# A change to a kernel

A Trainium2 kernel in Tile. Each change is traced through the code before it is run; then its result is given, and at the end why.

## The inputs

From the reference program:

~~~python
kernel_name = 'mk_decoder_postln_d4_seqx_r8_a9c818'
~~~

The reference program's inputs, by name, type and shape:

~~~text
x: float32 [16, 64, 128]
ctx_1024: float32 [16, 64, 128]
mask_BxSx1_ff1: float32 [16, 64, 1]
mask_BxS2_bk0: bool [16, 64]
mask_SxS2_bk1: bool [64, 64]
mask_Bx1xSxS2_ik1: int32 [16, 1, 64, 64]
L0_attn_Wq_w: float32 [128, 128]
L0_attn_Wq_b: float32 [128]
L0_attn_Wk_w: float32 [128, 128]
L0_attn_Wk_b: float32 [128]
L0_attn_Wv_w: float32 [128, 128]
L0_attn_Wv_b: float32 [128]
L0_attn_Wo_w: float32 [128, 128]
L0_attn_Wo_b: float32 [128]
L0_attn_Ww_w: float32 [16, 128]
L0_attn_Ww_b: float32 [16]
L0_attn_Wr_w: float32 [16, 128]
L0_attn_Wr_b: float32 [16]
L0_xattn_WQ: float32 [128, 128]
L0_xattn_bQ: float32 [128]
L0_xattn_WK: float32 [128, 128]
L0_xattn_bK: float32 [128]
L0_xattn_WV: float32 [128, 128]
L0_xattn_bV: float32 [128]
L0_xattn_WO: float32 [128, 128]
L0_xattn_bO: float32 [128]
L0_ffn_wqkv: float32 [2, 128, 1536]
L0_ffn_q_scale: float32 [2, 64]
L0_ffn_k_scale: float32 [2, 64]
L0_ffn_wo: float32 [2, 512, 128]
L0_ffn_ln_g: float32 [2, 128]
L0_ffn_ln_b: float32 [2, 128]
L0_ffn_w1: float32 [2, 128, 682]
L0_ffn_b1: float32 [2, 682]
L0_ffn_w2: float32 [2, 341, 128]
L0_ffn_b2: float32 [2, 128]
L1_attn_W_qkv: float32 [384, 128]
L1_xattn_Wq: float32 [128, 128]
L1_xattn_bq: float32 [128]
L1_xattn_Wk: float32 [128, 128]
L1_xattn_bk: float32 [128]
L1_xattn_Wv: float32 [128, 128]
L1_xattn_bv: float32 [128]
L1_xattn_Wo: float32 [128, 128]
L1_xattn_bo: float32 [128]
L1_ffn_scores: float32 [512, 8]
L1_ffn_expert_weights: float32 [512, 2]
L1_ffn_top_experts: int32 [512, 2]
L1_ffn_w1: float32 [128, 1024]
L1_ffn_w2: float32 [1024, 128]
L2_attn_W_in: float32 [128, 128]
L2_attn_b_in: float32 [128]
L2_attn_W_out: float32 [128, 128]
L2_attn_b_out: float32 [128]
L2_attn_decay: float32 []
L2_attn_mix: float32 []
L2_xattn_Wqkv: float32 [128, 384]
L2_xattn_bqkv: float32 [384]
L2_xattn_Wo: float32 [128, 128]
L2_xattn_bo: float32 [128]
L2_ffn_w_router: float32 [16, 128]
L2_ffn_gate_up_proj: float32 [16, 128, 512]
L2_ffn_down_proj: float32 [16, 256, 128]
L2_ffn_w_gate: float32 [256, 128]
L2_ffn_w_up: float32 [256, 128]
L2_ffn_w_down: float32 [128, 256]
L3_attn_W_q: float32 [128, 128]
L3_attn_W_k: float32 [128, 128]
L3_attn_W_v: float32 [128, 128]
L3_attn_W_o: float32 [128, 128]
L3_attn_b_o: float32 [128]
L3_attn_rel_emb: float32 [511, 8]
L3_xattn_Wq: float32 [128, 128]
L3_xattn_Wk: float32 [128, 128]
L3_xattn_Wv: float32 [128, 128]
L3_xattn_Wo: float32 [128, 128]
L3_ffn_Wg: float32 [8, 128]
L3_ffn_W1: float32 [8, 128, 512]
L3_ffn_b1: float32 [8, 512]
L3_ffn_W2: float32 [8, 512, 128]
L3_ffn_b2: float32 [8, 128]
~~~

## The kernel

This version passes the check below. Parts that the changes do not touch are left out, as marked.

~~~python
from contextlib import ExitStack
import numpy as np
import concourse.bacc as bacc
import concourse.bass as bass
import concourse.tile as tile
from concourse import mybir
from concourse._compat import with_exitstack
from concourse.bass_utils import run_bass_kernel_spmd
F32 = mybir.dt.float32
BF16 = mybir.dt.bfloat16
I32 = mybir.dt.int32
U8 = mybir.dt.uint8
AF = mybir.ActivationFunctionType
ALU = mybir.AluOpType
AX = mybir.AxisListType
PSUM = bass.MemoryType.PSUM
DRAM = bass.MemoryType.DRAM
P = 128
B, S, D = 16, 64, 128
N = B * S
HALF = 512
# ... lines 22 to 28 left out
        self.pool, self.shape, self.dtype, self.named = pool, shape, dtype, named
        self.name, self.real = named["name"], None
    def get(self):
        if self.real is None:
            self.real = self.pool.real().tile(self.shape, self.dtype, **self.named)
        return self.real
# ... lines 35 to 39 left out
    def __init__(self, room, at=None, ops=()):
# ... lines 41 to 43 left out
        self.at = at
# ... lines 45 to 57 left out
    def rearrange(self, pattern, **sizes):
        if self.done():
            return self.get().rearrange(pattern, **sizes)
        left, right = [
            [g.split() for g in side.replace("(", "|").replace(")", "|").split("|")]
            for side in pattern.split("->")
        ]
        groups = []
        for k, names in enumerate(left):
            groups += [names] if k % 2 else [[n] for n in names]
        dims = {}
        for names, size in zip(groups, self.at.shape):
            known = int(np.prod([sizes[n] for n in names if n in sizes]))
            free = [n for n in names if n not in sizes]
            for n in names:
                dims[n] = sizes.get(n)
            if free:
                dims[free[0]] = size // known
        flat = [n for names in groups for n in names]
        a = self.at.reshape([dims[n] for n in flat])
        out, order = [], []
        for k, names in enumerate(right):
            for g in [names] if k % 2 else [[n] for n in names]:
                out.append(int(np.prod([dims[n] for n in g])))
                order += g
        a = a.transpose([flat.index(n) for n in order]).reshape(out)
        return View(self.room, a, self.ops + (("rearrange", (pattern,), sizes),))
    def unsqueeze(self, axis):
        if self.done():
            return self.get().unsqueeze(axis)
        return View(self.room, np.expand_dims(self.at, axis), self.ops + (("unsqueeze", (axis,), {}),))
    def to_broadcast(self, shape):
        if self.done():
            return self.get().to_broadcast(shape)
        return View(
            self.room, np.broadcast_to(self.at, shape), self.ops + (("to_broadcast", (shape,), {}),)
        )
    def get(self):
        t = self.room.get()
        for name, args, named in self.ops:
            t = getattr(t, name)(*args, **named)
        return t
    def box(self):
        cols = int(np.prod(self.room.shape[1:]))
        low, high = int(self.at.flat[0]), int(self.at[tuple(n - 1 for n in self.at.shape)])
        last = self.at[(0,) + tuple(n - 1 for n in self.at.shape[1:])]
        return self.room.name, (low // cols, high // cols + 1, low % cols, int(last) % cols + 1)
class Pool:
    def __init__(self, script, name, bufs, open_now=None):
        self.script, self.name, self.bufs, self.now = script, name, bufs, open_now
    def real(self):
        return self.now
    def tile(self, shape, dtype, **named):
        kind = ((self.name, named.get("tag") or named["name"]), named.get("bufs") or self.bufs)
        if self.script.on:
            self.script.rooms[named["name"]] = kind
            return View(Room(self, shape, dtype, named))
        t = self.now.tile(shape, dtype, **named)
        self.script.rooms[t.tensor.name] = kind
        return t
# ... lines 118 to 124 left out
    return bass.IndirectOffsetOnAxis(ap=ap, axis=0)
# ... lines 126 to 142 left out
def _box(a):
# ... lines 144 to 148 left out
    if t is None:
        return None
    if not hasattr(a, "ap"):
        a = a[:]
    ap = [tuple(x) for x in a.ap]
    shape = [n for _, n in ap]
    if isinstance(t, bass.DRamTensorHandle):
        return None if t.name.startswith("in_") else (t.name, (0, 1, 0, 1), shape, a.dtype)
    row = ap[0][0] or 1
# ... lines 158 to 164 stand in the diff
        self.outs, self.ins = [], []
        self.then = named.pop("then", None)
        for k, a in enumerate(args):
# ... lines 168 to 170 left out
    def note(self, a, out):
        if isinstance(a, Late):
            self.note(a.view, out)
            if a.choice is not None:
# ... lines 175 to 191 left out
    def cost(self):
# ... lines 193 to 195 left out
        if self.engine == "tensor":
# ... lines 197 to 199 left out
            rows, width = still[2][0], int(np.prod(self.outs[0][2][1:]))
            cols = self.outs[0][2][0]
# ... lines 202 to 214 left out
        if ALU.pow in self.args or ALU.pow in self.named.values():
            return 0.4 + 0.155 * n
        if self.method == "tensor_scalar":
            return 0.25 + 0.9e-3 * n
        return 0.06 + (2.4e-3 if ALU.add in self.args else 2.05e-3) * n
class Watched:
    def __init__(self, engine, name, script):
        self._engine, self._name, self._script = engine, name, script
    def __getattr__(self, method):
        def call(*args, **named):
            if self._script.on:
# ... lines 226 to 231 stand in the diff
        return call
class Machine:
    def __init__(self, nc, script):
        self._nc = nc
        for e in ("tensor", "vector", "scalar", "gpsimd", "sync"):
            setattr(self, e, Watched(getattr(nc, e), e, script))
    def __getattr__(self, name):
        return getattr(self._nc, name)
class Node:
    def __init__(self, engine, first):
        self.engine, self.first, self.items = engine, first, []
        self.before, self.after, self.tiles = {}, [], {}
        self.cost, self.level, self.table, self.lead = 0.0, 0.0, None, 0.0
class Script:
    def __init__(self, tc):
# ... lines 247 to 252 stand in the diff
    def mark(self):
        self.marks.add(len(self.ops))
    def step(self, call, after, before, passed=()):
        self.steps.append((len(self.ops), call, set(after), set(before), passed))
    def in_bank(self, name):
        return name in self.rooms and self.rooms[name][0][0] == "pp"
    def pool_of(self, name):
        return self.rooms[name][0][0] if name in self.rooms else None
    def nodes(self):
        nodes, last, steps = [], {}, list(self.steps)
        walls = []
        for at, op in enumerate(self.ops):
            while steps and steps[0][0] <= at:
                _, call, ends, begins, passed = steps.pop(0)
# ... lines 267 to 292 left out
            for write, (name, box, *_) in sides:
                bank = self.in_bank(name)
# ... lines 295 to 318 left out
    def hold_rooms(self, nodes):
# ... lines 320 to 327 left out
        for tag, tiles in by_tag.items():
# ... lines 329 to 331 left out
            for old, new in zip(tiles, tiles[bufs:]):
                for u in users[new]:
                    if any(x in users[new] for x in u.before):
                        continue
                    for x in users[old]:
                        if x is not u:
                            u.before[x] = max(u.before.get(x, 0.0), 0.1 if x.engine != u.engine else 0.0)
        return {t: u for t, u in users.items() if self.in_bank(t)}
    def order(self, nodes):
        users = self.hold_rooms(nodes)
        for n in nodes:
            for b in n.before:
                b.after.append(n)
        for n in reversed(nodes):
            n.level = n.cost + max([a.level + a.before[n] for a in n.after] or [0.0])
# ... lines 347 to 353 stand in the diff
            opens.setdefault(u[0], []).append(t)
            waits.setdefault(u[0], set()).update(
                b for c in u for b in c.before if b.first < u[0].first
# ... lines 357 to 362 left out
        for n in nodes:
            free.setdefault(n.engine, 0.0)
            waiting.setdefault(n.engine, [])
            if not left[n]:
                waiting[n.engine].append(n)
# ... lines 368 to 381 left out
        while len(order) < len(nodes):
# ... lines 383 to 417 left out
            for a in n.after:
                left[a] -= 1
                ready[a] = max(ready[a], n.end + a.before[n])
                if not left[a]:
                    waiting[a.engine].append(a)
        return order
    def play(self):
        nodes = self.nodes()
        order = self.order(nodes)
        self.on = False
# ... lines 428 to 442 left out
class Kernel:
    def __init__(self, ctx, tc, dram, where):
        self.ctx, self.tc, self.dram, self.where = ctx, tc, dram, where
        self.script = Script(tc)
        self.nc = Machine(tc.nc, self.script)
        nc = self.nc
        self.keep = ctx.enter_context(tc.tile_pool(name="keep", bufs=1))
        self.xp = Pool(self.script, "xp", 2, ctx.enter_context(tc.tile_pool(name="xp", bufs=2)))
        self.lnp = Pool(self.script, "lnp", 2, ctx.enter_context(tc.tile_pool(name="lnp", bufs=2)))
        self.scratch = ctx.enter_context(tc.tile_pool(name="scratch", bufs=1, space=DRAM))
        self.tiles = {}
        self.local = ExitStack()
        self.lbp = Pool(
            self.script, "lbp", 2,
            self.local.enter_context(tc.tile_pool(name="lbp", bufs=2, side="right")),
        )
# ... lines 459 to 477 stand in the diff
                out=xt,
                in_=dram["x"][h * HALF : (h + 1) * HALF, :].rearrange("(a p) d -> p a d", p=P),
            )
            self.xt.append(xt)
        wide = dram["wide"]
        self.wide = self.keep.tile([P, wide.shape[1]], F32, tag="wide", name="wide")
        nc.sync.dma_start(
# ... lines 485 to 491 stand in the diff
        nc.gpsimd.memset(self.minus, -0.5)
        self.rows_in, self.rows_out = {}, {}
        for tag in ("sw", "tt"):
# ... lines 495 to 500 left out
        self.before = self.keep.tile([P, P], BF16, tag="before", name="before")
# ... lines 502 to 504 left out
    def load_small(self):
        nc, dram, keep = self.nc, self.dram, self.keep
        src = dram["mask_f"]
# ... lines 508 to 513 left out
        kp, am = dram["mask_kp"], dram["mask_am"]
        words = S // 4
        self.kp = self.lap.tile([P, 8, words], I32, tag="kp", name="kp")
        self.am = self.lap.tile([P, 2 * words], I32, tag="am", name="am")
        self.kt = self.lap.tile([P, 2], I32, tag="kt", name="kt")
        nc.sync.dma_start(out=self.kt, in_=dram["mask_kt"])
        for j in range(2):
            rows = slice(64 * j, 64 * j + 64)
# ... lines 522 to 527 left out
        for i, name in enumerate(("decay", "mix")):
            src = dram[name]
# ... lines 530 to 533 left out
    def load(self, *packs):
        for pack in packs:
            src = self.dram[pack]
            if pack in ("w0", "early", "w1", "w2", "local"):
                t = (self.lap if pack in ("w0", "early") else self.lbp).tile([P, src.shape[1]], F32, tag=pack, name=pack, bufs=1)
            else:
                pool = self.keep
                if pack in ("w9", "w10", "wt"):
                    pool = self.late
                elif pack in ("w5", "w7"):
                    pool = self.moe["sw"]
                t = pool.tile(
                    [P, src.shape[1]], F32, tag=pack, name=pack
                )
            self.nc.sync.dma_start(out=t, in_=src)
            self.tiles[pack] = t
    def g(self, name):
        pack, at, width = self.where[name]
        return self.tiles[pack][:, at : at + width]
# ... lines 553 to 727 stand in the diff
        nc.sync.dma_start(out=rest, in_=src.rearrange("a b -> (a b)").rearrange("(p n) -> p n", n=n))
        part = self.keep.tile([P, 3, n], BF16, tag=f"{tag}_part", name=f"{tag}_part")
        for i in range(3):
            nc.vector.tensor_copy(part[:, i, :], rest)
            if i < 2:
                nc.vector.tensor_tensor(rest, rest, part[:, i, :], ALU.subtract)
        mem = self.scratch.tile([3, width], BF16, tag=f"{tag}_mem", name=f"{tag}_mem")
        nc.sync.dma_start(out=mem.rearrange("c (p n) -> p c n", n=n), in_=part)
        return mem
    def pick(self, hot, left, falling, mx, cut, E, tag):
# ... lines 738 to 742 left out
        first = cut(4)
        nc.vector.tensor_reduce(first, eq, AX.X, ALU.max)
        nc.vector.tensor_tensor(hot, eq, first.unsqueeze(2).to_broadcast([P, 4, E]), ALU.is_equal)
    def route(self, h, tag, E, top, wr):
        nc, wp = self.nc, self.wp
        nm, K = f"{tag}{h}", 4 * top
        x, xt = self.x[h], self.xt[h]
        room = wp.tile([P, 1024], F32, tag=f"q4{h}", name=f"{nm}_small", bufs=1)
        at = [0]
# ... lines 752 to 756 left out
        ps = self.bank([P, 4, E], f"{nm}_pl")
# ... lines 758 to 777 left out
        pp = self.bank([P, 5, E], f"{nm}_pp")
        nc.tensor.matmul(pp, self.before, every, start=True, stop=False)
# ... lines 780 to 808 left out
        nc.vector.tensor_tensor_scan(end, self.g("one")[:, 0:E], nt, 0.0, ALU.mult, ALU.add)
# ... lines 810 to 854 left out
        nc.vector.tensor_scalar(values[:, 0, :, :], mine, self.g("row"), None, ALU.mult)
# ... lines 856 to 861 left out
        T = 7 if fixed else 15
# ... lines 863 to 895 left out
        nc, wp, nm = self.nc, self.wp, f"{tag}{h}"
        u0, k = units[0], len(units)
        rows = wp.tile([P, 2, D], F32, tag=f"ao{h}", name=f"{nm}_rows{u0}")
# ... lines 899 to 907 left out
            nc.tensor.transpose(pr[:, a, 0:n], rows[0:n, a, :], self.g("ident")[0:n, 0:n])
# ... lines 909 to 912 left out
        group, tc = f"{tag}{h}_back", self.tc
# ... lines 914 to 933 left out
        nc, wp, tag, E = self.nc, self.wp, "sw", 16
        nm, x, xt = f"sw{h}", self.x[h], self.xt[h]
        owner, index, _, _ = yield from self.route(h, tag, E, 1, "sw_wr")
# ... lines 937 to 949 left out
        ps = self.bank([P, 4, D], f"{nm}_ps")
        for i in range(4):
            self.group(ps[:, i, :], [(hid[:, f, bass.ts(i, P)], dn[:, f, :]) for f in range(2)])
        base = self.lnp.tile([P, 4, D], F32, tag=f"base{h}", name=f"base_{nm}", bufs=1)
# ... lines 954 to 957 left out
        ident = self.g("ident")
# ... lines 959 to 1026 left out
        stats = self.stats_of(h, nm)
# ... lines 1028 to 1033 left out
        nc, wp, tag, E = self.nc, self.wp, "tt", 8
# ... lines 1035 to 1042 left out
        w1, w2 = self.tt_w1, self.tt_w2.rearrange("p e c m -> p (e c m)")
# ... lines 1044 to 1074 left out
        stats = self.stats_of(h, nm)
# ... lines 1076 to 1092 left out
        nc, dram = self.nc, self.dram
# ... lines 1094 to 1105 left out
        nc, dram = self.nc, self.dram
        self.tt_w1 = self.moe["tt"].tile([P, 8 * HALF], F32, tag="w1", name="tt_w1")
        self.tt_w2 = self.moe["tt"].tile([P, 8, 4, D], F32, tag="w2", name="tt_w2")
# ... lines 1109 to 1117 left out
        self.tt_b1s = self.moe["tt"].tile([3, 8 * HALF], BF16, tag="b1", name="tt_b1s")
        self.tt_b2s = self.moe["tt"].tile([3, 8 * D], BF16, tag="b2", name="tt_b2s")
        nc.sync.dma_start(out=self.tt_b1s, in_=self.tt_b1)
        nc.sync.dma_start(out=self.tt_b2s, in_=self.tt_b2)
    def open_work(self):
        tc = self.tc
        self.stage = ExitStack()
        enter = self.stage.enter_context
        self.wp = Pool(self.script, "wp", 2, enter(tc.tile_pool(name="wp", bufs=2)))
        self.pp = Pool(self.script, "pp", 1, enter(tc.tile_pool(name="pp", bufs=1, space=PSUM)))
# ... lines 1128 to 1130 left out
            self.tc.tile_pool(name=f"moe_{name}", bufs=1, side="right")
# ... lines 1132 to 1134 left out
    def bank(self, shape, name, tag="t", bufs=2):
        return self.pp.tile(shape, F32, tag=tag, name=name, bufs=bufs)
    def two(self, name):
        return self.pp.tile([P, 2, HALF], F32, tag="s", name=name, bufs=3)
# ... lines 1139 to 1149 left out
        self.script.lead = 0.0
# ... lines 1151 to 1163 left out
        hs = self.wp.tile([P, 8, S], F32, tag=f"hs{h}", name=name, bufs=1)
# ... lines 1165 to 1170 left out
        ps = self.bank([P, HALF], name)
        for i in range(4):
            self.nc.tensor.transpose(ps[:, bass.ts(i, P)], src[:, i, :], self.g("ident"))
        return ps
    def norm(self, h, y, stats, tag):
        nc = self.nc
        st, mv, rstd = stats
# ... lines 1178 to 1180 left out
        xt = self.xp.tile([P, 4, D], F32, tag=f"xt{h}", name=f"xt_{tag}{h}")
# ... lines 1182 to 1185 left out
        self.xt[h] = xt
    def end(self, h, y, stats, tag, to="x"):
# ... lines 1188 to 1190 left out
        ps = self.turn(self.xt[h], f"px_{tag}{h}")
# ... lines 1192 to 1197 left out
    def whole(self, h, ps, base, tag, to="x"):
        nc = self.nc
        y = self.new_y(tag, h)
        stats = self.stats_of(h, tag)
        nc.vector.tensor_tensor(y, ps, base, ALU.add)
        for i in range(4):
            nc.vector.bn_stats(stats[0][:, i, 0, :], y[:, i, :])
        self.end(h, y, stats, tag, to)
    def add_bias(self, h, name, tag):
        t = self.lnp.tile([P, 4, D], F32, tag=f"base{h}", name=f"base_{tag}{h}", bufs=1)
        self.nc.gpsimd.tensor_tensor(
            t, self.xt[h], self.outs[name].unsqueeze(1).to_broadcast([P, 4, D]), ALU.add
        )
        return t
    def out_bias(self, tag, has_v):
# ... lines 1213 to 1219 left out
        ps = self.bank([P, D], f"{tag}_bvo")
# ... lines 1221 to 1223 left out
                start=par == 0, stop=par == 1,
            )
        nc.vector.tensor_tensor(out, ps, bo, ALU.add)
# ... lines 1227 to 1239 stand in the diff
        nc.vector.tensor_copy(am, self.am.bitcast(U8))
        nc.vector.tensor_copy(kt, self.kt.bitcast(U8))
        mp = keep.tile([P, 8, S], BF16, tag="mp", name="mp")
# ... lines 1243 to 1249 stand in the diff
            am[:, 1, :].unsqueeze(1).to_broadcast([P, 8, S]),
            ALU.max,
        )
# ... lines 1253 to 1259 stand in the diff
            mz.append(t)
        ca = []
        for i, name in enumerate(("causal", "causalT")):
            t = keep.tile([P, 1, S], BF16, tag=name, name=f"{name}_b")
            nc.vector.tensor_copy(t[:, 0, :], self.g(name))
            ca.append(t)
        self.mask_of = {"xa0": (mo, mo), "xa2": (mp, mpT), "xa3": tuple(mz), "lb": tuple(ca)}
    def small(self):
        nc, keep = self.nc, self.keep
        for name, width in (("ident", P), ("sel32", 2 * S), ("sel64", 2 * S), ("delta", 4)):
            t = keep.tile([P, width], BF16, tag=f"{name}_b", name=f"{name}_b")
            nc.vector.tensor_copy(t, self.g(name))
            setattr(self, f"{name}_b", t)
        self.causal_b = keep.tile([P, S], BF16, tag="causal_b", name="causal_b")
        nc.vector.tensor_copy(self.causal_b, self.g("causal"))
        self.neg = [[], []]
        for h in range(2):
            for n in range(3):
                t = keep.tile([P, P], BF16, tag=f"neg{h}{n}", name=f"neg{h}{n}")
                nc.gpsimd.memset(t, 0.0)
                self.neg[h].append(t)
        self.neg_at = [0, 0]
    def turned_max(self, h, mx, groups, name):
# ... lines 1283 to 1285 left out
        cols = neg.rearrange("p (g r) -> p g r", g=groups)
        nc.vector.tensor_copy(cols[:, :, 0:8], mx)
        nc.vector.tensor_tensor(cols[:, :, 8:16], mx, cols[:, :, 0:8], ALU.subtract)
        ps = self.bank([P, P], f"{name}_pm")
        nc.tensor.matmul(ps, neg, self.ident_b, start=True, stop=True)
# ... lines 1291 to 1300 left out
    def attention(self, h, tag, hd, scale, kv=None, bias=False, mask=None, by_token=False, to="x"):
        nc = self.nc
        heads, per, wide = D // hd, 32 // hd, hd + 1
        pairs = 8 // per
        units = 4 // pairs
        width = per * S
        T = pairs * P
        wp = self.wp
        kv = self.x[h] if kv is None else kv
        qk = []
        for n, src in (("k", kv), ("q", self.x[h])):
# ... lines 1312 to 1325 left out
        ps = self.bank([P, 4, D], f"{tag}_pv{h}")
# ... lines 1327 to 1341 left out
        stats = self.stats_of(h, tag)
# ... lines 1343 to 1441 left out
                nc.tensor.transpose(ps[:, pr, :], ao[:, pr, :], self.g("ident"))
# ... lines 1443 to 1477 left out
        for _ in range(3):
# ... lines 1479 to 1492 left out
        nc, wp = self.nc, self.wp
        tag, hd, heads, per, wide, pairs = "at3", 8, 16, 4, 9, 2
        width = per * S
        row = 16 * S
        T = pairs * P
# ... lines 1498 to 1560 left out
        base = self.add_bias(h, tag, tag)
        y = self.new_y(tag, h)
        stats = self.stats_of(h, tag)
# ... lines 1564 to 1663 left out
                nc.tensor.transpose(ps[:, pr, :], ao[:, pr, :], self.g("ident"))
# ... lines 1665 to 1689 left out
        wp, lw = self.wp, self.lbw
        def room(pool, tag, shape, name, bufs=1):
# ... lines 1692 to 1694 left out
        flat = [P, 8 * 2 * 65]
        own = [
            {"t1": e[0], "t2": e[2], "rq": room(wp, f"q4{h}", [P, 4, 2 * P], "rq0"),
             "rk": room(wp, f"k4{h}", [P, 4, 2 * P], "rk0"), "vv": room(wp, f"v{h}", flat, "vv0")},
            {"t1": e[1], "t2": room(lw, f"t2{h}", big, "t2"), "rq": room(lw, f"rq{h}", [P, 4, 2 * P], "rq1"),
             "rk": room(lw, f"rk{h}", [P, 4, 2 * P], "rk1"), "vv": room(lw, f"vv{h}", flat, "vv1")},
        ]
# ... lines 1702 to 1742 left out
    def local_layer(self, h, u, l, own, hs, xtok, last=None):
# ... lines 1744 to 1941 left out
        W = 2 * P
# ... lines 1943 to 1977 left out
    def sorted_ffn(self, h):
# ... lines 1979 to 2007 left out
        stats = self.stats_of(h, "sf")
# ... lines 2009 to 2015 left out
    def recurrence(self, h):
# ... lines 2017 to 2028 left out
        base = self.add_bias(h, "rc", "rc")
        yield
        st = wp.tile([P, HALF], F32, tag=f"hs{h}", name=f"rc_st{h}", bufs=1)
# ... lines 2032 to 2034 left out
        po = self.bank([P, 4, D], f"rc_po{h}")
        for i in range(4):
            self.group(po[:, i, :], [(st[:, bass.ts(i, P)], self.g("rc_wout"))])
        self.whole(h, po, base, "rc")
# ... lines 2039 to 2045 stand in the diff
        self.outs["at3"] = self.spread("at3_bo")
        sc = self.scalars
# ... lines 2048 to 2050 left out
        nc.sync.dma_start(out=ew, in_=self.dram["ew"].rearrange("(a p) k -> p a k", p=P))
# ... lines 2052 to 2068 left out
    def first(self, h):
# ... lines 2070 to 2082 left out
        yield from self.attention(h, "xa2", 4, 0.5, c, True, m["xa2"])
        yield from self.switch_ffn(h)
    def third(self, h, out):
# ... lines 2086 to 2091 stand in the diff
            self.tc.tile_pool(name="late", bufs=1, side="right")
        )
        self.open_moe("sw")
    def next_experts(self):
# ... lines 2096 to 2114 stand in the diff
        self.load_switch()
        self.prepare_late()
        self.drive(self.second(0), self.second(1))
        self.drive(self.relative_attention(0), self.relative_attention(1))
        self.script.step(self.next_experts, ("moe_sw",), ("moe_tt",), ("at3_mem",))
        self.load_top2()
        self.drive(self.third(0, out), self.third(1, out))
        self.script.play()
        self.close_work()
        self.moe_stack.close()
@with_exitstack
def decoder(ctx: ExitStack, tc: tile.TileContext, dram, where, out):
    Kernel(ctx, tc, dram, where).run(out)
def _constants():
    f = np.float32
    p = np.arange(P)
    c = {"ident": np.eye(P, dtype=f), "one": np.ones((P, P), f)}
# ... lines 2132 to 2138 stand in the diff
        rows = (p % n < 16)[:, None] & ((p % 8 // 4)[:, None] == np.arange(2)[None, :])
        c[f"sel{n}"] = np.repeat(rows, S, axis=1).astype(f)
    c["delta"] = ((p % 4)[:, None] == np.arange(4)[None, :]).astype(f)
    c["later"] = ((p[:, None] == p[None, :] - 1) & (p % S != 0)[None, :]).astype(f)
    c["upper"] = (p[:, None] < p[None, :]).astype(f)
    c["falling"] = np.tile(np.arange(16, 0, -1, dtype=f), (P, 1))
    for tag, edges, starts, steps in (
        ("sw", [128 * u for u in range(8)] + [1024 + 64 * u for u in range(8)], 64 * np.arange(7), 64 * np.arange(1, 8)),
        ("tt", [128 * u for u in range(16)], 128 * np.arange(15), 128 * np.arange(4)),
    ):
        edges = np.array(edges, dtype=f)
        widths = np.concatenate([edges[:1], edges[1:] - edges[:-1]])
        for name, v in (("edges", edges), ("widths", widths), ("starts", starts), ("steps", steps)):
            c[f"{tag}_{name}"] = np.tile(v.astype(f), (P, 1))
# ... lines 2153 to 2160 left out
    half = np.arange(0, d, 2, dtype=f)
    freqs = t[:, None] * (f(1.0) / f(10000.0) ** (half / f(d)))[None, :]
    freqs = np.concatenate([freqs, freqs], -1)
    base = (half + f(0.4 * d)) / f(1.4 * d)
    scale = base[None, :] ** ((t - S // 2) / f(32))[:, None]
    scale = np.concatenate([scale, scale], -1)
# ... lines 2167 to 2172 left out
def _layout(a):
    packs, where = {}, {}
# ... lines 2175 to 2186 left out
    def col(v):
        return rows_of(v.reshape(-1, 1))
    def by_parity(w, hd):
        m = w.shape[1]
        out = np.zeros((D // hd // 2, 2, hd, 2, 2, m), w.dtype)
        for par in range(2):
            for j in range(2):
                out[:, j, :, par, j, :] = w.reshape(-1, 2, hd, m)[:, par]
        return out.reshape(P, 4 * m)
    def bias_by_parity(v, hd):
# ... lines 2197 to 2208 stand in the diff
        "L0a_br": col(np.repeat(a["L0_attn_Wr_b"], 8)),
        "mask_q": a["mask_BxSx1_ff1"].reshape(8, P).T,
    }
    spreads = {"L0a_bo": a["L0_attn_Wo_b"].reshape(1, -1)}
    rows = {
        "L0a_bkvw": np.concatenate(
            [a["L0_attn_Wk_b"], a["L0_attn_Wv_b"], a["L0_attn_Ww_b"]]
        ).reshape(1, -1)
# ... lines 2217 to 2317 left out
~~~

## The check

Each version is built for the chip and then run in the instruction-level simulator with its race detector on. The run must end, and the outputs must be finite and agree with the reference within bounds. A version can fail by a data race, a semaphore race, a deadlock, NaN or inf, wrong values, a read of memory that it has not written, or a refusal by the build. The simulator fills memory that was never written with NaN and refuses most reads of bytes that still belong to an earlier tile. Tile gives a tile its slot at its first write; tiles of one tag take their slots in the order in which the code first writes them, while other ready work may be reordered; a deadlock over slots is found when the kernel is built.

## Change 1, to the kernel above

~~~diff
--- before.py
+++ after.py
@@ -158,7 +158,7 @@
     part, col = divmod(a.offset, row) if row > 1 else (0, a.offset)
     high = col + sum(s * (n - 1) for s, n in ap[1:]) + 1
     return t.name, (part, part + ap[0][1], col, high), shape, a.dtype
-TABLES = {AF.Exp: 1, AF.Gelu: 2, AF.Gelu_apprx_tanh: 2, AF.Tanh: 1}
+TABLES = {AF.Sqrt: 3, AF.Exp: 1, AF.Gelu: 2, AF.Gelu_apprx_tanh: 2, AF.Tanh: 1}
 class Op:
     def __init__(self, engine, method, args, named):
         self.engine, self.method, self.args, self.named = engine, method, args, named
@@ -226,6 +226,8 @@
                 self._script.ops.append(Op(self._name, method, args, named))
                 self._script.ops[-1].lead = self._script.lead
                 return None
+            if method == "dma_start":
+                self._script.loaded(named["out"])
             return getattr(self._engine, method)(
                 *map(real, args), **{k: real(a) for k, a in named.items()}
             )
@@ -247,6 +249,13 @@
         self.tc, self.nc, self.on = tc, tc.nc, False
         self.ops, self.rooms, self.marks, self.steps = [], {}, set(), []
         self.lead = 0.0
+        self.arrive, self.issued, self.moved = {}, 0.7, 2.0
+    def loaded(self, out):
+        self.issued += 0.5
+        size = 4.0 * float(np.prod([n for _, n in out.ap] if hasattr(out, "ap") else out.shape))
+        self.moved = max(self.moved, self.issued + 1.0) + size / 330e3
+        t = out.tensor.name
+        self.arrive[t] = max(self.arrive.get(t, 0.0), self.moved + 2.0)
     def start(self):
         self.on = True
         self.ops, self.marks, self.steps = [], set(), []
@@ -347,7 +356,7 @@
         for n in nodes:
             n.level += n.lead
         left = {n: len(n.before) for n in nodes}
-        ready = {n: 0.0 for n in nodes}
+        ready = {n: max([self.arrive.get(t, 0.0) for t in n.tiles] or [0.0]) for n in nodes}
         todo = {t: len(u) for t, u in users.items()}
         opens, waits = {}, {}
         for t, u in users.items():
@@ -459,19 +468,23 @@
         self.late = Pool(self.script, "late", 1)
         self.moe = {n: Pool(self.script, f"moe_{n}", 1) for n in ("sw", "tt")}
         self.early = ExitStack()
-        self.lap = self.early.enter_context(tc.tile_pool(name="lap", bufs=1, side="right"))
-        self.x, self.xt = [], []
-        for h in range(2):
-            x = self.xp.tile([P, HALF], F32, tag=f"x{h}", name=f"x_in{h}", bufs=1)
-            nc.sync.dma_start(out=x, in_=dram["xT"][:, bass.ts(h, HALF)])
-            self.x.append(x)
-        self.load("cols", "w0")
-        self.load("const", "early")
+        self.lap = Pool(
+            self.script, "lap", 1,
+            self.early.enter_context(tc.tile_pool(name="lap", bufs=1, side="right")),
+        )
+        self.x, self.xt = [None, None], []
+        self.xb = self.lap.tile([P, N], F32, tag="xb", name="x_in")
+        nc.sync.dma_start(out=self.xb, in_=dram["xT"])
+        self.load("w0", "cols")
         rows = dram["rows"]
-        self.rows = self.lap.tile([1, rows.shape[1]], F32, tag="rows", name="rows")
-        nc.sync.dma_start(out=self.rows, in_=rows)
+        self.kvw_bias = self.lap.tile([P, rows.shape[1]], F32, tag="rows", name="rows")
+        nc.sync.dma_start(
+            out=self.kvw_bias, in_=bass.AP(rows.tensor, rows.offset, [[0, P], [1, rows.shape[1]]])
+        )
+        self.load("early", "const")
         self.ctxT = self.keep.tile([P, N], F32, tag="ctxT", name="ctxT")
         nc.sync.dma_start(out=self.ctxT, in_=dram["ctxT"])
+        self.load("w1")
         for h in range(2):
             xt = self.xp.tile([P, 4, D], F32, tag=f"xt{h}", name=f"xt_in{h}")
             nc.sync.dma_start(
@@ -485,7 +498,7 @@
             out=self.wide, in_=bass.AP(wide.tensor, wide.offset, [[0, P], [1, wide.shape[1]]])
         )
         self.load_small()
-        self.load("w1", "local", "w2", "w3", "w4", "w6")
+        self.load("local", "w2", "w3", "w4", "w6")
         self.eps = self.keep.tile([P, 1], F32, tag="eps", name="eps")
         nc.gpsimd.memset(self.eps, EPS)
         self.minus = self.keep.tile([P, 1], F32, tag="minus", name="minus")
@@ -553,175 +566,124 @@
     def spread(self, name):
         _, at, width = self.where[name]
         return self.wide[:, at : at + width]
-    def xcat(self, t):
-        return self.x[t // 8][:, (t % 8) * S : (t % 8) * S + S]
-    def row(self, name):
-        _, at, width = self.where[name]
-        return self.rows[:, at : at + width]
-    def psum(self, pool, name, tag="t"):
-        return pool.tile([P, HALF], F32, tag=tag, name=name)
     def group(self, out, pairs):
         for n, (lhsT, rhs) in enumerate(pairs):
             self.nc.tensor.matmul(out, lhsT, rhs, start=n == 0, stop=n == len(pairs) - 1)
-    def bias_rows(self, out, name):
-        ones = self.g("one")[0:1, : out.shape[0]]
-        self.nc.tensor.matmul(out, ones, self.row(name), start=False, stop=True)
-    def base(self, bias, tag):
-        if bias is None:
-            return self.xt
-        out = []
-        for h in range(2):
-            t = self.lnp.tile([P, 4, D], F32, tag=f"base{h}", name=f"base_{tag}{h}", bufs=1)
-            self.nc.gpsimd.tensor_tensor(
-                t, self.xt[h], self.spread(bias).unsqueeze(1).to_broadcast([P, 4, D]), ALU.add
-            )
-            out.append(t)
-        return out
-    def close(self, pool, h, y, tag):
-        nc = self.nc
-        stats = self.lnp.tile([P, 4, 6], F32, tag=f"stats{h}", name=f"stats_{tag}{h}")
-        mv = self.lnp.tile([P, 4, 2], F32, tag=f"mv{h}", name=f"mv_{tag}{h}")
-        rstd = self.lnp.tile([P, 4], F32, tag=f"rstd{h}", name=f"rstd_{tag}{h}")
-        xt = self.xp.tile([P, 4, D], F32, tag=f"xt{h}", name=f"xt_{tag}{h}")
-        for i in range(4):
-            nc.vector.bn_stats(stats[:, i, :], y[:, i, :])
-        for i in range(4):
-            nc.vector.bn_aggr(mv[:, i, :], stats[:, i, :])
-        nc.gpsimd.tensor_tensor(
-            rstd, mv[:, :, 1], self.eps.to_broadcast([P, 4]), ALU.add
-        )
-        nc.gpsimd.tensor_tensor(rstd, rstd, self.minus.to_broadcast([P, 4]), ALU.pow)
-        for i in range(4):
-            nc.vector.tensor_scalar(
-                xt[:, i, :], y[:, i, :], mv[:, i, 0:1], rstd[:, i : i + 1], ALU.subtract, ALU.mult
-            )
-        self.xt[h] = xt
-        if tag == "tt":
-            return
-        ps = self.psum(pool, f"px_{tag}{h}")
-        for i in range(4):
-            nc.tensor.transpose(ps[:, bass.ts(i, P)], xt[:, i, :], self.g("ident"))
-        x = self.xp.tile([P, HALF], F32, tag=f"x{h}", name=f"x_{tag}{h}", bufs=1)
-        nc.scalar.copy(x, ps)
-        self.x[h] = x
-    def project(self, pool, h, w, src, tag):
-        ps = pool.tile([P, 4, D], F32, tag="t", name=f"po_{tag}{h}")
-        for i in range(4):
-            at = h * HALF + i * P
-            self.group(ps[:, i, :], [(src[:, at : at + P], w)])
-        return ps
     def new_y(self, tag, h):
         return self.xp.tile([P, 4, D], F32, tag=f"y{h}", name=f"y_{tag}{h}", bufs=1)
-    def project_close(self, pool, w, src, bias, tag):
-        base = self.base(bias, tag)
+    def linear_attention(self):
+        nc, lap, wp = self.nc, self.lap, self.wp
+        xb, blk8, par2 = self.xb, self.g("blk8"), self.g("par2")
+        half = lap.tile([P, 1], F32, tag="half", name="la_half")
+        nc.gpsimd.tensor_scalar(half, self.g("L0a_br"), 0.5, 1.0, ALU.mult, ALU.mult)
+        turns = lambda t: t.rearrange("p a (b s) -> p a b s", s=B)
+        kvs, vms, scale = [], [], []
+        for u in range(2):
+            kv = lap.tile([P, 4, 272], F32, tag=f"kv{u}", name=f"la_kv{u}")
+            for a in range(2):
+                ps = self.two(f"la_kvw{u}{a}")
+                for i in range(2):
+                    gr = 4 * u + 2 * a + i
+                    nc.tensor.matmul(
+                        ps[:, i, 0:272], xb[:, bass.ts(gr, P)], self.g("L0a_kvw"), start=True, stop=True
+                    )
+                nc.vector.tensor_tensor(
+                    kv[:, 2 * a : 2 * a + 2, :], ps[:, :, 0:272],
+                    self.kvw_bias.unsqueeze(1).to_broadcast([P, 2, 272]), ALU.add,
+                )
+            sq = lap.tile([P, 4, P], F32, tag="ksq", name=f"la_ksq{u}")
+            nc.scalar.activation(sq, kv[:, :, 0:P], AF.Square)
+            kn = lap.tile([P, 4, 16], F32, tag=f"kn{u}", name=f"la_kn{u}")
+            nc.vector.tensor_reduce(
+                kn.rearrange("p g n -> p (g n)"),
+                sq.rearrange("p g (n d) -> p (g n) d", d=8), AX.X, ALU.add,
+            )
+            w = lap.tile([P, 4, 16], F32, tag=f"th{u}", name=f"la_w{u}")
+            nc.scalar.activation(w, kv[:, :, 256:272], AF.Tanh, scale=0.5)
+            kvs.append(kv)
+            scale.append((kn, w))
+        both = self.two("la_pq")
+        for i in range(2):
+            nc.tensor.matmul(both[:, i, :], self.g("L0a_wq"), xb[:, bass.ts(i, HALF)], start=True, stop=True)
+        q = wp.tile([P, 2, HALF], F32, tag="e1", name="la_q", bufs=3)
+        nc.scalar.activation(q, both, AF.Identity, bias=self.g("L0a_bq"))
+        qs = wp.tile([P, 2, HALF], F32, tag="e1", name="la_qs", bufs=3)
+        nc.scalar.activation(qs, q, AF.Square)
+        both = self.two("la_pr")
+        for i in range(2):
+            nc.tensor.matmul(both[:, i, :], self.g("L0a_wr"), xb[:, bass.ts(i, HALF)], start=True, stop=True)
+        f = wp.tile([P, 2, HALF], F32, tag="e1", name="la_f", bufs=3)
+        nc.scalar.activation(f, both, AF.Tanh, bias=half, scale=0.5)
+        both = self.two("la_ss")
+        for i in range(2):
+            nc.tensor.matmul(both[:, i, :], blk8, qs[:, i, :], start=True, stop=True)
+        for kn, w in scale:
+            nc.scalar.activation(kn, kn, AF.Sqrt, scale=4.0)
+        nc.scalar.activation(qs, both, AF.Sqrt, scale=4.0)
+        for u, (kn, w) in enumerate(scale):
+            nc.vector.tensor_scalar(kn, kn, 2e-12, None, ALU.max)
+            nc.vector.reciprocal(kn, kn)
+            nc.vector.scalar_tensor_tensor(kn, w, 1.0, kn, ALU.add, ALU.mult)
+            c = lap.tile([P, 2, 4, 16], F32, tag=f"c{u}", name=f"la_c{u}")
+            for i in range(2):
+                nc.vector.tensor_scalar(c[:, i, :, :], kn, par2[:, i : i + 1], None, ALU.mult)
+            for g in range(4):
+                vm = lap.tile([P, 2, P], F32, tag="vm", name=f"la_vm{u}{g}", bufs=3)
+                for i in range(2):
+                    nc.gpsimd.tensor_tensor(
+                        vm[:, i, :].rearrange("p (n d) -> p n d", d=8),
+                        kvs[u][:, g, P : 2 * P].rearrange("p (n d) -> p n d", d=8),
+                        c[:, i, g, :].unsqueeze(2).to_broadcast([P, 16, 8]), ALU.mult,
+                    )
+                vms.append(vm)
+        nc.vector.tensor_scalar(qs, qs, 2e-12, None, ALU.max)
+        nc.vector.reciprocal(qs, qs)
+        nc.vector.scalar_tensor_tensor(f, f, 1.0, qs, ALU.add, ALU.mult)
+        att = [lap.tile([P, 8, S], F32, tag=f"att{h}", name=f"la_att{h}") for h in range(2)]
+        spare = ("q41", "k41", "q40")
+        for u in range(2):
+            out = self.bank([P, 32, B], f"la_o{u}")
+            for n in range(4):
+                pair, low = divmod(n, 2)
+                a = self.two(f"la_a{u}{n}")
+                for g in (2 * pair, 2 * pair + 1):
+                    for j in range(2):
+                        k = 2 * low + j
+                        rows = slice(32 * k, 32 * k + 32)
+                        at = 256 * (g % 2)
+                        nc.tensor.matmul(
+                            a[:, j, at : at + 256], kvs[u][rows, g, 0:P], vms[4 * u + g][rows, :, :],
+                            start=True, stop=True,
+                        )
+                am = wp.tile([P, 8, P], F32, tag=spare[(4 * u + n) % 3], name=f"la_am{u}{n}", bufs=1)
+                nc.vector.tensor_tensor(
+                    am, a.rearrange("p j (b m) -> p (j b) m", m=P),
+                    blk8.unsqueeze(1).to_broadcast([P, 8, P]), ALU.mult,
+                )
+                self.script.mark()
+                for i in range(8):
+                    j, g, b = i // 4, i // 2 % 2, i % 2
+                    at = (2 * pair + g) * 8 + 4 * low + 2 * j + b
+                    nc.tensor.matmul(
+                        out[:, at, :], am[:, i, :], turns(q)[:, u, at, :], start=True, stop=True
+                    )
+                self.script.mark()
+            for h in range(2):
+                own = slice(8 * h, 8 * h + 8)
+                nc.vector.tensor_tensor(
+                    att[h][:, :, 32 * u : 32 * u + 32].rearrange("p s b -> p b s"),
+                    out[:, :, own], turns(f)[:, u, :, own], ALU.mult,
+                )
         for h in range(2):
-            ps = self.project(pool, h, w, src, tag)
-            y = self.new_y(tag, h)
-            self.nc.vector.tensor_tensor(y, ps, base[h], ALU.add)
-            self.close(pool, h, y, tag)
-    def unit_rows(self, work, pool, t, blocks, tag):
-        nc = self.nc
-        for h in range(2):
-            c = bass.ts(h, HALF)
-            sq = work.tile([P, HALF], F32, tag="usq", name=f"usq_{tag}{h}")
-            nc.scalar.activation(sq, t[:, c], AF.Square)
-            ss = self.psum(pool, f"uss_{tag}{h}")
-            self.group(ss, [(blocks, sq)])
-            nrm = work.tile([P, HALF], F32, tag="usq", name=f"unrm_{tag}{h}")
-            nc.scalar.activation(nrm, ss, AF.Sqrt)
-            nc.vector.tensor_scalar(nrm, nrm, 1e-12, None, ALU.max)
-            nc.vector.reciprocal(nrm, nrm)
-            nc.gpsimd.tensor_tensor(t[:, c], t[:, c], nrm, ALU.mult)
-    def linear_attention(self):
-        nc, tc, x = self.nc, self.tc, list(self.x)
-        with (
-            tc.tile_pool(name="la", bufs=2) as work,
-            tc.tile_pool(name="la1", bufs=1) as one,
-            tc.tile_pool(name="la_t", bufs=4, space=PSUM) as pt,
-            tc.tile_pool(name="la_a", bufs=1, space=PSUM) as pa,
-            tc.tile_pool(name="la_o", bufs=2, space=PSUM) as po,
-        ):
-            q = one.tile([P, N], F32, name="la_q")
-            r = one.tile([P, N], F32, name="la_r")
-            for h in range(2):
-                c = bass.ts(h, HALF)
-                ps = self.psum(pt, f"la_pq{h}")
-                self.group(ps, [(self.g("L0a_wq"), x[h])])
-                nc.scalar.activation(q[:, c], ps, AF.Identity, bias=self.g("L0a_bq"))
-                ps = self.psum(pt, f"la_pr{h}")
-                self.group(ps, [(self.g("L0a_wr"), x[h])])
-                nc.scalar.activation(r[:, c], ps, AF.Sigmoid, bias=self.g("L0a_br"))
-            self.unit_rows(work, pt, q, self.g("blk8"), "la")
-            q_sb = q.rearrange("p (s b) -> p s b", b=S)
-            r_bs = r.rearrange("p (s b) -> p b s", b=S)
-            x_sb = [t.rearrange("p (s b) -> p s b", b=S) for t in x]
-            att = one.tile([P, N], F32, name="la_att")
-            att_bs = att.rearrange("p (s b) -> p b s", b=S)
-            blk8 = self.g("blk8")
-            out = None
-            for gr in range(8):
-                xg = work.tile([P, P], F32, tag="xg", name=f"la_xg{gr}")
-                for h in range(2):
-                    nc.gpsimd.tensor_copy(
-                        xg.rearrange("p (s b) -> p s b", b=8)[:, 8 * h : 8 * h + 8, :],
-                        x_sb[h][:, :, gr * 8 : gr * 8 + 8],
-                    )
-                kvw = self.psum(pt, f"la_kvw{gr}")
-                nc.tensor.matmul(kvw[:, :272], xg, self.g("L0a_kvw"), start=True, stop=False)
-                self.bias_rows(kvw[:, :272], "L0a_bkvw")
-                ksq = work.tile([P, 16, 8], F32, tag="ksq", name=f"la_ksq{gr}")
-                k3 = kvw[:, 0:128].rearrange("p (h d) -> p h d", d=8)
-                v3 = kvw[:, 128:256].rearrange("p (h d) -> p h d", d=8)
-                nc.scalar.activation(ksq, k3, AF.Square)
-                kn = work.tile([P, 16], F32, tag="kn", name=f"la_kn{gr}")
-                nc.vector.tensor_reduce(kn, ksq, AX.X, ALU.add)
-                nc.scalar.activation(kn, kn, AF.Sqrt)
-                nc.vector.tensor_scalar(kn, kn, 1e-12, None, ALU.max)
-                nc.vector.reciprocal(kn, kn)
-                ku = work.tile([P, 16, 8], F32, tag="ku", name=f"la_ku{gr}")
-                nc.vector.tensor_tensor(
-                    ku, k3, kn.unsqueeze(2).to_broadcast([P, 16, 8]), ALU.mult
-                )
-                w = work.tile([P, 16], F32, tag="w", name=f"la_w{gr}")
-                nc.scalar.activation(w, kvw[:, 256:272], AF.Sigmoid)
-                vw = work.tile([P, 16, 8], F32, tag="vw", name=f"la_vw{gr}")
-                nc.vector.tensor_tensor(
-                    vw, v3, w.unsqueeze(2).to_broadcast([P, 16, 8]), ALU.mult
-                )
-                vm = work.tile([P, 8, P], F32, tag="vm", name=f"la_vm{gr}")
-                nc.gpsimd.tensor_tensor(
-                    vm,
-                    vw.rearrange("p h d -> p (h d)").unsqueeze(1).to_broadcast([P, 8, P]),
-                    self.g("pos8").unsqueeze(2).to_broadcast([P, 8, P]),
-                    ALU.mult,
-                )
-                a = pa.tile([P, 8, P], F32, tag="a", name=f"la_a{gr}")
-                for i in range(2):
-                    nc.tensor.matmul(
-                        a[:, 4 * i : 4 * i + 4, :],
-                        ku.rearrange("p h d -> p (h d)"),
-                        vm[:, 4 * i : 4 * i + 4, :],
-                        start=True,
-                        stop=True,
-                    )
-                am = work.tile([P, 8, P], F32, tag="am", name=f"la_am{gr}")
-                nc.vector.tensor_tensor(
-                    am, a, blk8.unsqueeze(1).to_broadcast([P, 8, P]), ALU.mult
-                )
-                if gr % 4 == 0:
-                    out = po.tile([P, 32, 16], F32, tag="o", name=f"la_o{gr}")
-                qg = work.tile([P, 8, 16], F32, tag="qg", name=f"la_qg{gr}")
-                nc.gpsimd.tensor_copy(
-                    qg.rearrange("p b s -> p s b"), q_sb[:, :, gr * 8 : gr * 8 + 8]
-                )
-                for b in range(8):
-                    nc.tensor.matmul(
-                        out[:, (gr % 4) * 8 + b, :], am[:, b, :], qg[:, b, :], start=True, stop=True
-                    )
-                if gr % 4 == 3:
-                    at = slice((gr // 4) * 32, (gr // 4) * 32 + 32)
-                    nc.vector.tensor_tensor(att_bs[:, at, :], out, r_bs[:, at, :], ALU.mult)
-            self.project_close(pt, self.g("L0a_wo"), att, "L0a_bo", "la")
+            base = self.add_bias(h, "la", "la")
+            po = self.bank([P, 4, D], f"po_la{h}")
+            flat = att[h].rearrange("p s b -> p (s b)")
+            for i in range(4):
+                nc.tensor.matmul(
+                    po[:, i, :], flat[:, bass.ts(i, P)], self.g("L0a_wo"), start=True, stop=True
+                )
+            self.whole(h, po, base, "la")
+            self.script.mark()
     def exact_rows(self, src, width, tag):
         nc, n = self.nc, width // P
         rest = self.keep.tile([P, n], F32, tag=f"{tag}_rest", name=f"{tag}_rest")
@@ -1227,13 +1189,13 @@
         return out
     def masks(self):
         nc, keep = self.nc, self.keep
-        o = self.wp.tile([P, 8, S], F32, tag="qf0", name="mo_f", bufs=1)
+        o = self.lap.tile([P, 8, S], F32, tag="mf", name="mo_f", bufs=2)
         mq = self.g("mask_q").unsqueeze(2).to_broadcast([P, 8, S])
         nc.vector.tensor_tensor(o, self.mk, mq, ALU.mult)
         nc.vector.tensor_scalar(o, o, 0.0, 1.0, ALU.is_gt, ALU.subtract)
         mo = keep.tile([P, 8, S], BF16, tag="mo", name="mo")
         nc.vector.tensor_scalar(mo, o, BIG, None, ALU.mult)
-        kp = self.wp.tile([P, 8, S], F32, tag="kf0", name="kp_f", bufs=1)
+        kp = self.lap.tile([P, 8, S], F32, tag="mf", name="kp_f", bufs=2)
         am = keep.tile([P, 2, S], F32, tag="amf", name="am_f")
         kt = keep.tile([P, 8], F32, tag="ktf", name="kt_f")
         nc.vector.tensor_copy(kp, self.kp.bitcast(U8))
@@ -1243,7 +1205,7 @@
         mpT = keep.tile([P, 8, S], BF16, tag="mpT", name="mpT")
         nc.vector.tensor_tensor(kp, kp, am[:, 0, :].unsqueeze(1).to_broadcast([P, 8, S]), ALU.max)
         nc.vector.tensor_scalar(mp, kp, -BIG, None, ALU.mult)
-        ko = self.wp.tile([P, 8, S], F32, tag="kf1", name="kpT_f", bufs=1)
+        ko = self.lap.tile([P, 8, S], F32, tag="mf", name="kpT_f", bufs=2)
         nc.vector.tensor_tensor(
             ko,
             kt.unsqueeze(2).to_broadcast([P, 8, S]),
@@ -1253,7 +1215,7 @@
         nc.vector.tensor_scalar(mpT, ko, -BIG, None, ALU.mult)
         mz = []
         for i, name in enumerate(("mask_i", "mask_iT")):
-            src = self.wp.tile([P, 8, S], I32, tag=f"hs{i}", name=f"raw{i}", bufs=1)
+            src = self.lap.tile([P, 8, S], I32, tag="mf", name=f"raw{i}", bufs=2)
             nc.sync.dma_start(out=src, in_=self.dram[name].rearrange("(a p) k -> p a k", p=P))
             t = keep.tile([P, 8, S], BF16, tag=f"mz{i}", name=f"mz{i}")
             nc.vector.tensor_scalar(t, src, 0.0, -BIG, ALU.is_equal, ALU.mult)
@@ -2039,7 +2001,6 @@
         yield
     def prepare(self):
         nc, keep = self.nc, self.keep
-        self.outs = {}
         for tag in ("xa0", "xa1"):
             self.outs[tag] = self.out_bias(tag, True)
         self.outs["rc"] = self.spread("rc_bout")
@@ -2086,6 +2047,9 @@
         c = self.ctxT[:, h * HALF : (h + 1) * HALF]
         yield from self.attention(h, "xa3", 8, 8.0**-0.5, c, False, self.mask_of["xa3"])
         yield from self.top2_ffn(h, out)
+    def open_local(self):
+        self.early.close()
+        self.lbw.now = self.local.enter_context(self.tc.tile_pool(name="lbw", bufs=2, side="right"))
     def turn_over(self):
         self.local.close()
         self.late.now = self.ctx.enter_context(
@@ -2096,19 +2060,17 @@
         self.moe_stack.close()
         self.open_moe("tt")
     def run(self, out):
+        self.open_work()
+        self.lbw = Pool(self.script, "lbw", 2)
+        self.outs = {"la": self.spread("L0a_bo")}
+        self.hs = [None, None]
+        self.script.start()
         self.linear_attention()
-        self.open_work()
+        self.small()
         self.masks()
-        self.small()
-        self.early.close()
-        self.lbw = Pool(
-            self.script, "lbw", 2,
-            self.local.enter_context(self.tc.tile_pool(name="lbw", bufs=2, side="right")),
-        )
         self.prepare()
         self.rotary_tables()
-        self.hs = [None, None]
-        self.script.start()
+        self.script.step(self.open_local, ("lap",), ("lbw",))
         self.drive(self.first(0), self.first(1))
         self.script.step(self.turn_over, ("lbp", "lbw"), ("late", "moe_sw"))
         self.load("w5", "w7", "w9", "w10", "wt")
@@ -2132,7 +2094,7 @@
     c["blk8"] = (p[:, None] // 8 == p[None, :] // 8).astype(f)
     for hd in (8, 4):
         c[f"hm{hd}"] = ((p % 32)[:, None] // hd == np.arange(32 // hd)[None, :]).astype(f)
-    c["pos8"] = (p[:, None] % 8 == np.arange(8)[None, :]).astype(f)
+    c["par2"] = (p[:, None] // 16 % 2 == np.arange(2)[None, :]).astype(f)
     c["causal"] = np.where(np.arange(S)[None, :] > (p % S)[:, None], -BIG, 0.0).astype(f)
     c["causalT"] = np.where(np.arange(S)[None, :] < (p % S)[:, None], -BIG, 0.0).astype(f)
     for n in (32, 64):
@@ -2197,12 +2159,12 @@
         return by_parity(v.reshape(D, 1), hd).reshape(P, 2, 2)[:, :, 0] * 1
     const = _constants()
     local = {k: const.pop(k) for k in list(const) if k[:3] in ("cos", "sin") or k == "later"}
-    first = ("blk8", "pos8", "sel32", "sel64", "causalT", "delta")
+    first = ("blk8", "par2", "sel32", "sel64", "causalT", "delta")
     pack("early", {k: const.pop(k) for k in first})
     pack("const", const)
     pack("local", local)
     packs["x"] = a["x"].reshape(N, D)
-    packs["xT"] = np.ascontiguousarray(a["x"].reshape(N, D).T)
+    packs["xT"] = np.ascontiguousarray(a["x"].transpose(2, 1, 0).reshape(D, N))
     packs["ctxT"] = np.ascontiguousarray(a["ctx_1024"].reshape(N, D).T)
     cols = {
         "L0a_bq": col(a["L0_attn_Wq_b"]),
~~~

### Trace

1. Hunks in order.
- `TABLES` gains `AF.Sqrt: 3`.
- `Watched.call` calls `loaded(named["out"])` for an unscripted `dma_start`. `loaded` fills `arrive`, and `order` seeds `ready` from it.
- `__init__`: `lap` becomes a `Pool`. `xb` [128,1024] replaces the two `x` halves, and `kvw_bias` is a partition broadcast of `rows`. The load order changes.
- `linear_attention` is rewritten on `lap`, `wp` tags `e1`, `q41`, `k41`, `q40`, and PSUM tags `s` and `t`. Several helpers go.
- `masks` uses `lap` tag `mf`, bufs=2.
- `prepare` loses `self.outs = {}`; `open_local` is new; `run` records everything from the start.
- `pos8` becomes `par2`; `xT` becomes `transpose(2, 1, 0)`.

2. Layout of `xb`. The removed code viewed `x` columns as `(s b)` with b=64, so x is [16,64,128]. The new column is 16·b + s. A 128-column group `gr` holds batches 8gr..8gr+7, and token partition p = 16·local + s. `par2` is `p // 16 % 2`, which picks the even or odd batch within 32 rows. Rows 32k..32k+31 hold local batches 2k and 2k+1.

3. Do indices agree from `a` through `out`? For u=0, n=0: pair=0, low=0, g=0,1, j=0,1. `a[:, j, 256*(g%2):+256]` takes K=32, M=128, moving 2x128. After `"p j (b m) -> p (j b) m"`, index i = 4j + 2(g%2) + b. Reading i=5 gives j=1, g=0, b=1, at=3; rows 32..63 with parity 1 hold batch 3. Agreement. Middle: n=2 is pair=1, low=0; i=2 gives g=1, so at=(2+1)·8=24, group 3 batch 0. Last: u=1, n=3, i=7: at = 3·8+4+2+1 = 31. All 32 entries of `out` [128,32,16] are covered; that tile is 2048 bytes, one bank.

4. Algebra. sigmoid(z) = (1+tanh(z/2))/2. `kn = sqrt(4·ss)` = 2|k|; `(w+1)*1/kn` = sigmoid/|k|. It scales v per head although k is raw. `am` keeps only equal heads through `blk8`, so scaling v's head equals scaling k's head. The floor 2e-12 is twice 1e-12. For q, the `blk8` matmul broadcasts each head's sum; the factor goes into `f`, on output partition m of the same head. `half` is 0.5·br, inside scale·in + bias with scale 0.5: tanh((z+br)/2). Exact up to rounding.

5. Output. `att[h]` is [P,8,64], column 64·s + b, with s from `own` = 8h..8h+7. u=0 writes b 0..31 and u=1 writes b 32..63, so every byte is written before `flat` is read. Chunks of 128 columns match `xt`'s `(a p)` token order. Shapes [P,32,8] agree for all three operands.

6. PSUM. Can two row tiles write one bank at once? In one `a` tile, bank j gets only k = 2·low + j, for both g. Different row tiles land in different banks j=0,1. The next user of that slot waits for the DVE product. The skill's TensorE page permits starts 0/32/64/96, and k=3 starts at 96. Each `start=True` matmul is a complete group, and a second start clears bits and leaves data, so disjoint columns survive. Tags: `s` 3x2 banks plus `t` 2 banks = 8.

7. Operands. `kvw` add, `am` product and `att` product each have one PSUM tensor input. GpSimd reads only SBUF operands, `kv`, `c` and weights among them. Matmul widths are 272, 512, 256 and 16, all within a bank.

8. Does `vm` with bufs=3 deadlock? Eight tiles are written in code before any matmul reads one, so in plain code order vm3 would wait for vm0's later readers. The ops are recorded, though, and `hold_rooms` adds `u.before[x]` for users of the tile three back. Run: vm0..2 free. vm3 waits for readers of vm0, namely n=0 and n=1 of u=0, which need vm0 and vm1 only. vm4 waits for vm1's same readers. vm5 and vm6 wait for n=2,3, which need vm2 and vm3. vm7 waits for vm4's readers, u=1 n=0,1, needing vm4 and vm5. No cycle at op level. The emitted order then has each release before its reuse. Whether the node builder merges successive GpSimd operations is in left-out lines; if it did, vm2 and vm3 could land in one node. The new `mark()` calls around the eight `out` matmuls indicate grouping of TensorE runs, and those groups do not include a later vm reader.

9. `level` is computed in reverse code order. A backward edge reads `a.level` while still 0.0. That only lowers a priority; `left` still counts all edges, so no operation is issued early.

10. Other tags. `e1` holds q, qs, f: exactly three. `am` rotates q41, k41, q40; the fourth waits for the first's eight matmuls, which need only `out` and `q`. `ksq` bufs=1 waits for one reduce. In `mf`, kpT_f waits for mo_f, raw0 for kp_f, raw1 for kpT_f: forward edges only. `t` order la_o0, la_o1, po_la0, px_la0 has each release independent of later tiles.

11. Lifetime of `lap`. Real tiles made through `Pool` now enter `rooms` by `t.tensor.name`, and `start` does not clear `rooms`. The step names `("lap",)` as ending and `("lbw",)` as beginning. `early` (sel32, causalT, delta) is read in `small` and `masks`, before the step. The right-hand stack is lbp, lap, then lbw in lap's place, closed last-in first. Would `rotary_tables` use `lbw` before the step? Its body is left out; the printed `lbw` uses are in the local layer.

12. New names. `self.outs = {"la": ...}` is set before `add_bias(h, "la", ...)`, and `prepare` adds to it. `self.hs` and `self.lbw` are set before `start`. `self.x` is None until `end` writes it; nothing in the new layer reads it. `kvw_bias` needs width 272 = 128+128+16; the printed entry gives that, although the closing of `rows` is left out.

13. `loaded`: printed DMAs pass `out=` by keyword, and tiles have `.tensor.name`, as `Pool.tile` itself uses. Whether replay goes through it with real tiles is in left-out lines. It affects estimated times only if the attributes exist.

14. Space. New `lap` items: xb 4096, kv 8704, vm 3072, att 4096, mf 4096, ksq 2048, rows 1088, small ones about 2 KB; near 29 KB. It now coexists with `wp`, but not with `lbw`, whose printed rooms alone come near 25 KB before `t2`. The total cannot be formed.

15. Weighing. Indices, scaling, banks and slots close. The riskiest new access is vm3's write into vm0's slot, closed by `u.before[x]` in `hold_rooms`. What remains is the unseen node merging and the space. The forecast is a pass.

Verdict before the run: it passes the check (chance of passing: 77 in 100).

### Result

The version passed the check. It also gave the right result on a Trainium2 chip.

## Why change 1 passed

A near version failed with a data race:

~~~text
PsumBankConflict: PSUM bank conflict (core 0): PE WRITE(la_a0_258) and the earlier PE WRITE(la_a0_258) both use PSUM bank 0, partitions 0-31, and nothing orders them: the earlier instruction is PE instruction #18 and engine PE is only synchronized with PE instructions through #8. PSUM collision: two Tensor Engine matmuls from different row tiles (stationary operands at SBUF partitions 0 and 32, tiling mode 32x128) write the same PSUM bank quadrant (partitions 0-127 and 0-127) without ordering. The PE array runs different row tiles of one tiling mode concurrently; on trn2 this is NRT error 1004 (PSUM_COLLISION) at 4 or more fp32 columns per matmul and silently wrong sums at 1-2 columns.
[cut]
~~~

From that version to this one:

~~~diff
--- before.py
+++ after.py
@@ -644,20 +644,27 @@
         for u in range(2):
             out = self.bank([P, 32, B], f"la_o{u}")
-            for g in range(4):
-                gr = 4 * u + g
-                a = self.pp.tile([P, 8, P], F32, tag="s", name=f"la_a{gr}", bufs=3)
-                for j in (0, 2, 1, 3):
-                    rows = slice(32 * j, 32 * j + 32)
+            for n in range(4):
+                pair, low = divmod(n, 2)
+                a = self.two(f"la_a{u}{n}")
+                for g in (2 * pair, 2 * pair + 1):
+                    for j in range(2):
+                        k = 2 * low + j
+                        rows = slice(32 * k, 32 * k + 32)
+                        at = 256 * (g % 2)
+                        nc.tensor.matmul(
+                            a[:, j, at : at + 256], kvs[u][rows, g, 0:P], vms[4 * u + g][rows, :, :],
+                            start=True, stop=True,
+                        )
+                am = wp.tile([P, 8, P], F32, tag=spare[(4 * u + n) % 3], name=f"la_am{u}{n}", bufs=1)
+                nc.vector.tensor_tensor(
+                    am, a.rearrange("p j (b m) -> p (j b) m", m=P),
+                    blk8.unsqueeze(1).to_broadcast([P, 8, P]), ALU.mult,
+                )
+                self.script.mark()
+                for i in range(8):
+                    j, g, b = i // 4, i // 2 % 2, i % 2
+                    at = (2 * pair + g) * 8 + 4 * low + 2 * j + b
                     nc.tensor.matmul(
-                        a[:, 2 * j : 2 * j + 2, :], kvs[u][rows, g, 0:P], vms[gr][rows, :, :],
-                        start=True, stop=True,
-                    )
-                am = wp.tile([P, 8, P], F32, tag=spare[gr % 3], name=f"la_am{gr}", bufs=1)
-                nc.vector.tensor_tensor(am, a, blk8.unsqueeze(1).to_broadcast([P, 8, P]), ALU.mult)
-                self.script.mark()
-                for b in range(8):
-                    nc.tensor.matmul(
-                        out[:, g * 8 + b, :], am[:, b, :], turns(q)[:, u, g * 8 + b, :],
-                        start=True, stop=True,
+                        out[:, at, :], am[:, i, :], turns(q)[:, u, at, :], start=True, stop=True
                     )
                 self.script.mark()
~~~

The rewrite could most easily have broken in how the K=32 `a` products share PSUM. Each `a` from `self.two` is [P, 2, 512] F32, two 2 KiB banks. With `k = 2 * low + j` and output `a[:, j, at : at + 256]`, bank j takes one row tile per trip: partitions 0 and 32 when low is 0, 64 and 96 when low is 1. Both values of g reuse that same row tile in the other half of the bank.

The near version wrote `a[:, 2 * j : 2 * j + 2, :]`, 256 columns per j, so j=0 and j=1 shared the first bank and j=2 and j=3 the second. The order `(0, 2, 1, 3)` put another matmul between them but no wait. The message reports this: bank 0, both writes named `la_a0_258`, stationary operands at partitions 0 and 32, which `rows` gives for j=0 and j=1.

The deciding rule is in the message and in the Trainium skill's PSUM page: matmuls of different row tiles of one tiling mode must not write one PSUM bank quadrant at once, and queue order does not prevent it. Between owners of a slot, the DVE product `am` reads the old tile before the next one is written.

The trace in hindsight. The forecast was right. Step 6 decided it: it asked whether two row tiles can write one bank at once and closed that with `k = 2·low + j`, bank by bank. Step 7's list of matmul widths leaves out the 128 columns of each `po` product, which also fit in a bank. Recounting gives the same figures: `at` = 3, 24 and 31, six plus two banks, and about 29 KB of new `lap` items. Step 8's doubt about node merging, step 11's about `rotary_tables`, step 13's about replay and step 14's about the total rested on left-out lines. The passing run settles that none of them broke this version, without showing how. Step 15 ranked the `vm` slot reuse as riskiest, whereas the near run shows the bank split to be the place that failed; step 6 had already covered it.

To carry over. When matmuls with K=32 at different start partitions fill one PSUM tile, compute for each the row tile and the 2 KiB bank, and check that row tiles of one tiling mode sharing a bank quadrant have a wait or an explicit drain between them. Alternating banks in issue order supplies no such wait.
